# A change to a kernel

A Trainium2 kernel in raw Bass. Each change is traced through the code before it is run; then its result is given, and at the end why.

## The inputs

The reference program's inputs, by name, type and shape:

~~~text
x: float32 [8, 112, 512]
ctx_1024: float32 [8, 375, 256]
L0_attn_wq: float32 [512, 512]
L0_attn_wk: float32 [512, 512]
L0_attn_wv: float32 [512, 512]
L0_attn_wo: float32 [512, 512]
L0_xattn_Wq: float32 [512, 2048]
L0_xattn_Wk: float32 [256, 2048]
L0_xattn_Wv: float32 [256, 2048]
L0_xattn_Wo: float32 [2048, 512]
L0_xattn_gq: float32 [128]
L0_xattn_gk: float32 [128]
L0_ffn_gate_w: float32 [8, 512]
L0_ffn_gate_bias: float32 [8]
L0_ffn_shared_gw: float32 [1408, 512]
L0_ffn_shared_dw: float32 [512, 704]
L0_ffn_up_w: float32 [8, 704, 512]
L0_ffn_down_w: float32 [8, 512, 352]
~~~

## The kernel

This version passes the check below. Parts that the changes do not touch are left out, as marked.

~~~python
from contextlib import ExitStack
import concourse.bass as bass
from concourse import mybir
F32 = mybir.dt.float32
F32R = mybir.dt.float32r
U32 = mybir.dt.uint32
ALU = mybir.AluOpType
ACT = mybir.ActivationFunctionType
AX_X = mybir.AxisListType.X
P = 128
BANK = 512
B, T, D = 8, 112, 512
TOK = B * T
DC = D // P
HALF = B // 2
HT = HALF * T
# ... lines 17 to 19 left out
SA_HEADS, SA_DH, WINDOW = 16, 32, 64
# ... lines 21 to 23 left out
XA_HEADS, XA_DH = 16, 128
KV, CD = 375, 256
CC = CD // P
KT_N = 3
KT = KV // KT_N
KVP = KV + 1
PAIRS = XA_HEADS // 2
PW = 2 * XA_DH
# ... lines 32 to 45 stand in the diff
    eng.wait_ge(sem, i * per + n)
def run_slots(eng, slot, head, lag, groups):
# ... lines 48 to 55 left out
def round_high(pool, hi, raw, zero):
    zeros = zero[0:raw.shape[0], 0:1]
    if len(raw.shape) == 3:
        zeros = zeros.unsqueeze(2)
    return pool.tensor_tensor(hi, raw, zeros.broadcast_to(list(raw.shape)), ALU.add)
def three_products(pe, out, st_hi, st_lo, mv_hi, mv_lo, first, last):
    pe.matmul(out, st_hi, mv_hi, start=first, stop=False)
    pe.matmul(out, st_lo, mv_hi, start=False, stop=False)
    return pe.matmul(out, st_hi, mv_lo, start=False, stop=last)
def layer_norm_stages(env, sem, x, rows, tiles, groups=1):
    st, mv, rstd, half = env["ln_stats"], env["ln_mv"], env["ln_rstd"], env["neg_half"]
    ends = [tiles * (g + 1) // groups for g in range(groups)]
    def stat(dve, t):
        dve.bn_stats(st[0:rows, t, :], x[0:rows, t, :]).then_inc(sem["ln_stat"], 1)
        dve.wait_ge(sem["ln_stat"], t + 1)
        dve.bn_aggr(mv[0:rows, t, :], st[0:rows, t, :]).then_inc(sem["ln_mean"], 1)
    def power(pool, g):
# ... lines 73 to 75 left out
        pool.tensor_scalar(part, mv[0:rows, start:end, 1], LN_EPS, None, ALU.add).then_inc(sem["ln_eps"], 1)
        pool.wait_ge(sem["ln_eps"], g + 1)
        pool.tensor_tensor(part, part, half[0:rows, start:end], ALU.pow).then_inc(sem["ln_pow"], 1)
# ... lines 79 to 83 left out
def turn_stages(nc, env, sem, norm_done, banks):
    resid, hi, lo, ident = env["resid"], env["xT_hi"], env["xT_lo"], env["ident"]
    n = len(banks)
    views = [bank[:, 0:DC * P].rearrange("p (c t) -> p c t", c=DC) for bank in banks]
# ... lines 88 to 94 left out
    def high(act, t):
        act.wait_ge(sem["turned"], t + 1)
        act.copy(hi[:, :, t * P:(t + 1) * P], views[t % n]).then_inc(sem["turn_hi"], 1)
    def low(dve, t):
# ... lines 99 to 109 left out
def land_views(nc):
    def views(user, wanted):
        with ExitStack() as es:
            return {n: es.enter_context(nc.sbuf_tensor(f"{user}_{n}", [P] + shape, dt))[:] for n, shape, dt in wanted}
    v = views("land_xa", [("ctx", [B, 2 * CC, KV], F32R), ("wk_raw", [CC, PW], F32),
                          ("wk_hi", [CC, PW], F32R), ("wk_lo", [CC, PW], F32R), ("wq_raw", [DC, PW], F32),
                          ("wq_hi", [DC, PW], F32R), ("wq_lo", [DC, PW], F32R)])
# ... lines 117 to 124 stand in the diff
    wanted = [("qT_hi", [2, TOK], F32R), ("qT_lo", [2, TOK], F32R), ("q_sq", [2, HT], F32), ("k_sq", [KT_N * PW], F32),
              ("k_hat", [KT_N * PW], F32), ("kT_place", [2 * 2 * KVP], F32), ("nat_raw", [2, KT_N * CD], F32)]
    with ExitStack() as es:
        v = {n: es.enter_context(nc.sbuf_tensor("front_" + n, [P] + shape, dt))[:] for n, shape, dt in wanted}
        for n, shape in (("front_banks", [2, BANK]), ("k01_ps", [BANK])):
            v[n] = es.enter_context(nc.psum_tensor("front_" + n, [P] + shape, F32))[:]
        return v
def expert_views(nc):
    F, E, NB = F32, EXPERTS, SLOT_TILES
    pad = 2 * 2 * TOK + 2 * HT + 2 * 2 * KVP + 2 * KT_N * PW - 2 * HC * TOK - 4 * HT
    front = [("h_hi", [HC, TOK], F32R), ("h_lo", [HC, TOK], F32R), ("silu_g", [2, HT], F), ("h_full", [2, HT], F), ("pad", [pad], F),
# ... lines 136 to 138 left out
    blocks = [("x_nat", [2, D], F), ("xb_hi", [D], F32R), ("xb_lo", [D], F32R),
# ... lines 140 to 143 left out
              ("ends", [E], F), ("starts", [E], F), ("passed", [NB, E], F), ("owner_f", [NB], F), ("owner", [NB], U32),
              ("slots_f", [2 * TILES], F), ("slots", [2 * TILES], U32)]
# ... lines 146 to 152 stand in the diff
                v.setdefault(n, es.enter_context(nc.psum_tensor(f"ex_{raw}_{n}", [P] + shape, F32))[:])
    v["logitsT"] = v["logitsT"][0:2 * E]
    v["gate_hi"], v["gate_lo"] = v["gate_hl"][:, :, 0], v["gate_hl"][:, :, 1]
    return v
def self_attention(nc, env, xT, x, ctxT, wvT, w_quads, w_pairs, ctx_nat, gains):
    N = QUADS * B
    LOWEST = -3.0e38
    resid, xT_hi, xT_lo, ident = env["resid"], env["xT_hi"], env["xT_lo"], env["ident"]
    ctx, wv_hi, wv_lo = env["ctx"], env["wv_hi"], env["wv_lo"]
    SPAN = HALF + 1
    with ExitStack() as es:
        def sb(name, shape, dt=F32):
# ... lines 165 to 171 left out
        xT_raw = sb("xT_raw", [P, DC, TOK])
# ... lines 173 to 182 left out
        y_ps = ps("y_ps", [P, BANK])
        proj_ps = ps("proj_ps", [P, BANK])
        names = """x_loaded ctx_loaded wo_loaded xT_hi_done xT_lo_done wv_hi_done wv_lo_done consts_set ctx_hi_done ctx_lo_done
            wo_hi_done wo_lo_done v_ready v_copied proj_ready proj_copied scores_ready max_ready shifted_done
# ... lines 187 to 193 stand in the diff
        turn, turn_high, turn_low = turn_stages(nc, env, sem, sem["ln_done"], [proj_ps])
        block = es.enter_context(nc.Block())
        k_view = scores_ps[0:KT, 1:1 + KT_N, 0:PW]
        q_view = [scores_ps[:, 0, 0:HT], probsT_ps[:, 0:HT]]
# ... lines 198 to 203 left out
        PROJ_SLOTS = {0: (4, 7), 1: (7, 10), 2: (10, 15), 3: (15, 16)}
        ctx_slots = {7: 0, 11: 1, 15: 2, 19: 3, 27: 4, 29: 5}
        wo_slots = {3: 0, 4: 1, 5: 2, 6: 3}
        def wait(eng, name, n):
            if n > 0:
                eng.wait_ge(sem[name], n)
# ... lines 210 to 215 left out
        def copies_in(s):
            first, last = PROJ_SLOTS.get(s - 1, (0, 0))
            late = [last - 1] if last > first else []
            first, last = PROJ_SLOTS.get(s, (0, 0))
# ... lines 220 to 222 left out
        def places(buf, q, b):
# ... lines 224 to 226 left out
            at = b % HALF
# ... lines 228 to 231 left out
        def tile_cols(t):
            at = t * P - (HALF * T if t >= HALF else 0)
# ... lines 234 to 244 left out
        def ctx_part(k):
            half, b = divmod(k, HALF)
            return ctx_raw[:, :, b * KV:(b + 1) * KV], half
        @block.sync
        def _(sp):
            def load_w(w, q):
                wait(sp, w + "_lo_done", q - 1)
                sp.dma_start(w_raw[:, q % 2, WHICH[w], :], w_quads[q, :, WHICH[w], :]).then_inc(sem[f"{w}_{q % 2}_loaded"], 16)
# ... lines 253 to 259 stand in the diff
            load_w("wk", 1)
# ... lines 261 to 265 left out
            sp.dma_start(wo_raw, w_quads[:, :, 2, :].rearrange("q p n -> p q n")).then_inc(sem["wo_loaded"], 16)
            sp.dma_start(resid[:], x).then_inc(sem["x_loaded"], 16)
            sp.wait_ge(sem["xT_lo_done"], 2 * DC)
            sp.dma_start(ctx_raw, ctxT[:, :, 0:HALF * KV]).then_inc(sem["ctx_loaded"], 16)
            sp.wait_ge(sem["wo_lo_done"], QUADS)
            sp.dma_start(env["wk_raw"].rearrange("p a n -> p (a n)"), w_pairs[0, :, 4 * PW:6 * PW]).then_inc(first["wk_loaded"], 16)
            sp.dma_start(env["wq_raw"].rearrange("p a n -> p (a n)"), w_pairs[0, :, 0:4 * PW]).then_inc(first["wq_loaded"], 16)
            sp.dma_start(env["gain_in"][:], gains).then_inc(first["gains_loaded"], 16)
            sp.wait_ge(sem["ctx_lo_done"], HALF)
            sp.dma_start(ctx_raw, ctxT[:, :, HALF * KV:B * KV]).then_inc(sem["ctx_loaded"], 16)
            sp.wait_ge(sem["exp_done"], N)
            sp.dma_start(env["nat_raw"][0:KT, 0], ctx_nat[0, :, 0, :]).then_inc(first["nat_raw_0_loaded"], 16)
        @block.gpsimd
        def _(pool):
            pool.memset(ident[:], 0.0).then_inc(sem["consts_set"], 1)
            pool.memset(mask[:], 0.0).then_inc(sem["consts_set"], 1)
            pool.memset(env["neg_half"][:], -0.5).then_inc(sem["consts_set"], 1)
            pool.memset(env["ones"][:], 1.0).then_inc(sem["consts_set"], 1)
            pool.memset(env["zero"][:], 0.0).then_inc(sem["consts_set"], 1)
            pool.memset(env["sum_eps"][:], XA_DH * RMS_EPS).then_inc(sem["consts_set"], 1)
            pool.wait_ge(sem["consts_set"], 6)
            pool.affine_select(out=ident[:], in_=ident[:], compare_op=ALU.not_equal, fill=1.0, base=0,
                               pattern=[[-1, P]], channel_multiplier=1).then_inc(sem["consts_set"], 1)
            pool.affine_select(out=mask[0:T], in_=mask[0:T], compare_op=ALU.is_ge, fill=MASKED, base=WINDOW // 2,
                               pattern=[[0, QUAD], [-1, T]], channel_multiplier=1).then_inc(sem["consts_set"], 1)
            def power(t):
# ... lines 292 to 295 left out
                pool.tensor_tensor(part, part, half[:, t:t + 1], ALU.pow).then_inc(sem["ln_pow"], 1)
# ... lines 297 to 336 left out
            for k in (6, 7):
                part, _ = ctx_part(k)
# ... lines 339 to 342 left out
        def _(act):
            def split_hi(w, q):
                wait(act, f"{w}_{q % 2}_loaded", 16 * (q // 2 + 1))
                if q >= 2:
                    wait(act, "proj_ready", all_proj(q - 2))
                act.copy(qk_hi[:, q % 2, WHICH[w], :], w_raw[:, q % 2, WHICH[w], :]).then_inc(sem[w + "_hi_done"], 1)
            def copy_projection(n):
# ... lines 350 to 352 left out
                act.copy((qT, kT)[k][:, q, g * HT:(g + 1) * HT], src).then_inc(sem["proj_copied"], 1)
            def copy_values(b):
                wait(act, "v_ready", b + 1)
                wait(act, "o_ready", QUADS * (b - 2))
                act.copy(V[0:T, b % 3, :], proj_ps[0:T, :]).then_inc(sem["v_copied"], 1)
# ... lines 358 to 366 stand in the diff
                act.copy(wv_hi[:, c, :], wv_raw[:, c, :]).then_inc(sem["wv_hi_done"], 1)
# ... lines 368 to 378 left out
            def outputs_high(u):
                b, q = divmod(u, QUADS)
                wait(act, "o_ready", u + 1)
                if b >= HALF:
                    wait(act, "y_ready", QUADS * (b - 3) + q - 3)
                act.copy(places(oT_hi, q, b), o_copies(u)).then_inc(sem["oT_hi_done"], 1)
            def copy_probsT(u):
                wait(act, "probsT_ready", u + 1)
                wait(act, "o_ready", u - 1)
                act.copy(probsT[0:T, u % 2, :], probsT_ps[0:T, 0:QUAD * T]).then_inc(sem["probsT_copied"], 1)
            def context_high(k):
# ... lines 390 to 393 left out
                act.copy(ctx[:, k, 0:CC, :], part).then_inc(sem["ctx_hi_done"], 1)
            def queries_out(h):
                act.wait_ge(first["q_ready"], h + 1)
                act.activation(qT_hi[:, h, 0:HT], q_view[h], ACT.Copy, scale=env["gain"][:, 0:1]).then_inc(first["q_hi_done"], 1)
# ... lines 398 to 447 left out
        def _(dve):
# ... lines 449 to 494 left out
            def context_low(k):
                part, _ = ctx_part(k)
# ... lines 497 to 562 left out
        def _(pe):
# ... lines 564 to 576 left out
            def values(b, chunks):
# ... lines 578 to 581 left out
                cols = slice(b * T, (b + 1) * T)
                for c in chunks:
                    wait(pe, "wv_lo_done", c + 1)
                    mm = three_products(pe, proj_ps[0:T, :], xT_hi[:, c, cols], xT_lo[:, c, cols],
# ... lines 586 to 591 stand in the diff
                for n in range(4):
                    wait(pe, "xT_lo_done", 2 * c + PROJ[n][1] + 1)
                    mm = project(scores_ps[:, n], n, c, c == 0, c == DC - 1)
# ... lines 595 to 601 stand in the diff
                wait(pe, "max_ready", QUAD * u)
                cols = slice(b * T, (b + 1) * T)
                for r in range(QUAD):
                    rows = slice(r * SA_DH, (r + 1) * SA_DH)
                    mm = pe.matmul(scores_ps[0:T, r, 0:T], qT[rows, q, cols], kT[rows, q, cols], start=True, stop=True)
# ... lines 607 to 623 left out
            def output_product(u):
# ... lines 625 to 631 left out
                three_products(pe, y_ps[:], oT_hi[:, q, tile_cols(t)], oT_lo[:, q, tile_cols(t)], wo_part(qk_hi, q),
                               wo_part(qk_lo, q), q == 0, q == QUADS - 1).then_inc(sem["y_ready"], 1)
# ... lines 634 to 692 left out
            for t in range(2):
                cols = slice(t * KT, (t + 1) * KT)
                for c in range(CC):
                    mm = three_products(pe, env["k01_ps"][0:KT, t * PW:(t + 1) * PW], ctx[:, 1, c, cols], ctx[:, 1, CC + c, cols],
# ... lines 697 to 707 stand in the diff
    ctx = env["ctx"]
    norm, ahead = env["cross_norm"], env["ex_first"]
    ln_stat, ln_power, ln_apply = layer_norm_stages(env, norm, resid, P, TILES, groups=TILES)
    with ExitStack() as es:
        def sb(name, shape, dt=F32):
            return es.enter_context(nc.sbuf_tensor("xa_" + name, shape, dt))
        def ps(name, shape):
            return es.enter_context(nc.psum_tensor("xa_" + name, shape, F32))
        v = expert_views(nc)
# ... lines 717 to 726 stand in the diff
        top_w, total, mix, over, run = v["top_w"], v["total"], v["mix"], v["over"], v["run"]
        n_tiles, ends, starts, passed = v["n_tiles"], v["ends"], v["starts"], v["passed"]
        owner_f, owner, slots_f, slots = v["owner_f"], v["owner"], v["slots_f"], v["slots"]
        gu_ps, et_ps, ey_ps = v["gu_ps"], v["et_ps"], v["ey_ps"]
        sb("front", [P, FRONT])
# ... lines 732 to 755 left out
        y_ps = ps("y_ps", [P, BANK])
# ... lines 757 to 761 left out
        sem = {n: es.enter_context(nc.semaphore("xa_" + n)) for n in names}
        sem.update(env["xa_first"])
# ... lines 764 to 768 left out
        names_x += [f"x_{k}_loaded" for k in range(2)] + [f"y_{k}_stored" for k in range(2)]
        names_x += [f"scattered_{t}" for t in range(TILES)]
        names_x += [f"got_{k}" for k in range(2 * TILES)]
        xs = {n: es.enter_context(nc.semaphore("ex_" + n)) for n in names_x + LN_SEMS}
        xs.update(env["ex_first"])
# ... lines 774 to 779 stand in the diff
            return 0 if u == 0 else TILES + u - 1
        SPARE = (LAST_U - 2) % RING
        def got_at(n):
            return got[:, n, :] if n < 6 else raw[SPARE][:, (n - 6) * D:(n - 5) * D]
# ... lines 784 to 787 left out
        def split_hi(pool, i, q, name, raw, hi, done, per, count):
            hold(pool, sem[name + "_loaded"], i, 16, 16 * (q + 1))
            hold(pool, sem[done], i, per, count)
            round_high(pool, hi[:], raw[:], env["zero"]).then_inc(sem[name + "_hi_done"], 1)
        def split_lo(dve, i, q, name, raw, hi, lo):
            hold(dve, sem[name + "_hi_done"], i, 1, q + 1)
            dve.tensor_tensor(lo[:], raw[:], hi[:].bitcast(F32), ALU.subtract).then_inc(sem[name + "_lo_done"], 1)
# ... lines 795 to 815 left out
        def joined_cols(j):
            at = j % HALF * 2 * T
# ... lines 818 to 827 left out
        def _(sp):
# ... lines 829 to 840 left out
            def load_weights(q, name):
                raw, cols = {name: (raw, cols) for raw, name, cols in loads}[name]
                if not isinstance(q, int) or q > 0:
                    sp.wait_ge(sem[name + "_lo_done"], q)
                sp.dma_start(raw[:, :, :].rearrange("p a n -> p (a n)"), w_pairs[q, :, cols]).then_inc(sem[name + "_loaded"], 16)
# ... lines 846 to 864 left out
            sp.dma_start(gate_w, gateT).then_inc(xs["gate_loaded"], 16)
            sp.dma_start(gate_b, gate_bias.partition_broadcast(P)).then_inc(xs["gate_loaded"], 16)
            sp.wait_ge(sem["nat_1_stored"], 16 * HALF)
            load_nat(1, 0, B + 1)
            sp.wait_ge(xs["consts_set"], 1)
# ... lines 870 to 882 left out
            sp.dma_start(raw[0][:, UP], w_units[UNIT_A, :, UP]).then_inc(xs["up_0_loaded"], 16)
            load_nat(2, 0, N - B + 2)
            sp.wait_ge(sem["k_ready"], 2 * (N - B + 3))
            sp.dma_start(raw[0][:, DOWN], w_units[UNIT_A, :, DOWN]).then_inc(xs["down_0_loaded"], 16)
            for u in range(N - B + 3, N):
                load_nat(u % B, 0, u)
            def load_up(u, unit):
                if u == RING:
                    sp.wait_ge(xs["up_lo_v"], 2)
# ... lines 892 to 908 stand in the diff
                    sp.wait_ge(xs["xb_turned"], j - 1)
                sp.dma_start(x_nat[:, j % 2, :], sorted_x[j * P:(j + 1) * P, :]).then_inc(xs[f"x_{j % 2}_loaded"], 16)
            def store_y(j):
                sp.wait_ge(xs["y_taken"], TILES + j + 1)
                sp.dma_start(sorted_y[j * P:(j + 1) * P, :], y_sb[:, j % 2, :]).then_inc(xs[f"y_{j % 2}_stored"], 16)
            for u in (1, 2):
                unit = unit_of(u)
# ... lines 916 to 939 left out
        def _(pool):
# ... lines 941 to 971 left out
            def slot(s, i):
# ... lines 973 to 1001 left out
                if s == B + 2:
                    pool.memset(y_sb[:, 0, :], 0.0).then_inc(xs["consts_set"], 1)
# ... lines 1004 to 1014 left out
            query_scale(0, 0, HALF)
# ... lines 1016 to 1024 stand in the diff
                ln_apply(pool, t)
# ... lines 1026 to 1034 left out
            pool.memset(h_blk[:, HID:HPAD], 0.0).then_inc(xs["consts_set"], 1)
# ... lines 1036 to 1038 left out
            for t in range(TILES):
                for k in range(2):
                    at = k * TILES + t
# ... lines 1042 to 1047 left out
            for n in range(GATHERS):
                t, k = divmod(n, 2)
                at = k * TILES + t
                pool.indirect_dma_start(got_at(n), None, sorted_y,
                                        bass.IndirectOffsetOnAxis(ap=slots[:, at:at + 1], axis=0)).then_inc(xs[f"got_{n}"], 16)
# ... lines 1053 to 1055 left out
        def _(act):
            def queries_out(i, p):
# ... lines 1058 to 1061 left out
                act.activation(q_sq[:, h, :], y_ps[:, 0:HT], ACT.Square).then_inc(sem["q_sq_done"], 1)
            def slot(s, i):
# ... lines 1064 to 1083 left out
                if 0 <= u < B:
                    act.wait_ge(sem[f"nat_raw_{u % 2}_loaded"], 16 * (u // 2 + 1))
# ... lines 1086 to 1088 left out
                    act.copy(nat[0:KT, u % 2, 0], nat_raw[0:KT, u % 2]).then_inc(sem["nat_hi_done"], 1)
                u = s - 2
                if 0 <= u < N:
                    hold(act, sem["probsT_ready"], i, B, u + 1)
                    hold(act, sem["c_ready"], i, B, u)
                    act.copy(probsT_hi[0:KT], turn_ps[0:KT, :, 0:KT_N * T]).then_inc(sem["probsT_hi_done"], 1)
# ... lines 1095 to 1104 left out
                if j is not None:
                    hold(act, sem["o_ready"], i, HALF, j + 1)
                    hold(act, sem["y_ready"], i, TILES, TILES * (j // HALF - 1) + min(2 * (j % HALF) + 2, TILES))
                    act.copy(oT_hi[:, :, joined_cols(j)], o_view).then_inc(sem["oT_hi_done"], 1)
# ... lines 1109 to 1111 left out
                if s in (N - 4, N - 3):
                    act.wait_ge(xs["up_0_loaded"], 16)
                    act.wait_ge(sem["k_ready"], 2 * s)
                    for c in (0, 1) if s == N - 4 else (2, 3):
                        act.copy(up_hi[:, c, :], raw[0][:, c * CHUNK:(c + 1) * CHUNK]).then_inc(xs["up_hi_done"], 1)
            act.wait_ge(sem["gain_ready"], 1)
            run_slots(act, slot, HEAD, 0, PAIRS)
            def up_high(u):
# ... lines 1120 to 1144 stand in the diff
                    act.wait_ge(xs["up_ready"], UPS + j)
                act.copy(xb_hi[:], et_ps[:, 0, :]).then_inc(xs["xb_hi_done"], 1)
            def context_high(u):
# ... lines 1148 to 1150 left out
                act.copy(cT_hi[:, :, :, u % 2 * T:(u % 2 + 1) * T], c_view).then_inc(sem["cT_hi_done"], 1)
            def probs_high(u):
                act.wait_ge(sem["probsT_ready"], u + 1)
                act.wait_ge(sem["c_ready"], u)
                act.copy(probsT_hi[0:KT], turn_ps[0:KT, :, 0:KT_N * T]).then_inc(sem["probsT_hi_done"], 1)
            def output_high(j, view):
                act.wait_ge(sem["o_ready"], j + 1)
                act.copy(oT_hi[:, :, joined_cols(j)], view).then_inc(sem["oT_hi_done"], 1)
# ... lines 1159 to 1161 left out
            act.copy(kT_hi[:, :, 0:KV], turn_ps[:, :, 0:KV]).then_inc(sem["kT_hi_done"], 1)
# ... lines 1163 to 1175 left out
            act.wait_ge(sem["y_ready"], TILES * (PAIRS - 1) + TILES - 2)
# ... lines 1177 to 1211 left out
        def _(dve):
# ... lines 1213 to 1219 left out
            def square_sum(i, s, second):
# ... lines 1221 to 1223 left out
                at = KT_N * T if second else KVP
# ... lines 1225 to 1248 left out
                    hold(dve, sem["y_ready"], i, TILES, tiles_by(u))
# ... lines 1250 to 1311 left out
            first_square_sums()
# ... lines 1313 to 1321 stand in the diff
                if j >= 1:
                    dve.wait_ge(xs["up_ready"], UPS + j)
# ... lines 1324 to 1330 stand in the diff
                count[0] += 1
# ... lines 1332 to 1374 left out
            def weigh():
# ... lines 1376 to 1380 left out
                step(dve.reciprocal(total[:, 1, :], total[:, 0, :]))
# ... lines 1382 to 1401 stand in the diff
                dve.wait_ge(xs["y_ready"], n + 1)
                if base == 0:
                    dve.wait_ge(xs[f"scattered_{t}"], 32)
                if base > 0:
                    dve.wait_ge(xs["combined"], 2 * t + 2)
                dve.tensor_tensor(resid[:, t, :], resid[:, t, :], ey_ps[:, n % 2, :], ALU.add).then_inc(xs["y_taken"], 1)
            def take(j):
                n = TILES + j
                dve.wait_ge(xs["y_ready"], n + 1)
# ... lines 1411 to 1414 left out
                dve.tensor_copy(y_sb[:, j % 2, :], ey_ps[:, n % 2, :]).then_inc(xs["y_taken"], 1)
# ... lines 1416 to 1436 left out
            def add(t, bank):
                dve.wait_ge(sem["y_ready"], TILES * (PAIRS - 1) + t + 1)
# ... lines 1439 to 1527 left out
        def _(pe):
# ... lines 1529 to 1544 left out
            def turn_squares(i, s, second):
# ... lines 1546 to 1548 left out
                at, b = KT_N * T if second else KVP, m % 2 * 2 + second
# ... lines 1550 to 1591 left out
            def slot(s, i):
# ... lines 1593 to 1599 left out
                if 0 <= u < N:
# ... lines 1601 to 1604 left out
                    for h in range(2):
                        for t in range(KT_N):
                            at = (2 * t + h) * XA_DH
# ... lines 1608 to 1620 left out
                        mm.then_inc(sem["y_ready"], 1)
# ... lines 1622 to 1688 left out
            def places():
# ... lines 1690 to 1695 left out
                              picked[:, t, :].unsqueeze(1).broadcast_to([P, later, E]), start=False, stop=(t == TILES - 2))
                pe.matmul(et_ps[:, 1, 0:TILES * E], every[:], picked[:].rearrange("p t e -> p (t e)"), start=True,
# ... lines 1698 to 1712 stand in the diff
                mm.then_inc(xs["up_ready"], 1)
            def dense_down(unit, t, base):
                n = base + t
                if t == 0:
                    pe.wait_ge(xs["down_lo_done"], unit + 1)
                    pe.wait_ge(xs["h_lo_done"], unit * UPS + HC)
                if t == HT // P:
                    pe.wait_ge(xs["h_lo_done"], unit * UPS + UPS)
# ... lines 1721 to 1730 stand in the diff
                if j >= 1:
                    pe.wait_ge(xs["xb_lo_done"], j)
                for c in range(DC):
                    mm = pe.transpose(et_ps[:, 0, c * P:(c + 1) * P], x_nat[:, j % 2, c * P:(c + 1) * P], ident[:])
                mm.then_inc(xs["xb_turned"], 1)
            def block_up(j):
# ... lines 1737 to 1741 left out
                for d in range(DC):
                    x_hi, x_lo = xb_hi[:, d * P:(d + 1) * P], xb_lo[:, d * P:(d + 1) * P]
                    for half in range(2):
                        w = slice(half * HID, (half + 1) * HID)
                        w_lo = slice(d * CHUNK + half * HID, d * CHUNK + (half + 1) * HID)
# ... lines 1747 to 1756 left out
            def block_down(j):
                u, n = j + 1, TILES + j
                pe.wait_ge(xs["hT_done"], j + 1)
                pe.wait_ge(xs[f"down_{u % RING}_loaded"], 16 * (u // RING + 1))
# ... lines 1761 to 1765 left out
                mm.then_inc(xs["y_ready"], 1)
# ... lines 1767 to 1771 left out
                mm.then_inc(sem["y_ready"], 1)
# ... lines 1773 to 1784 left out
            for h in range(2):
                for t in range(KT_N):
                    at = (2 * t + h) * XA_DH
# ... lines 1788 to 1842 left out
            pe.wait_ge(xs["consts_set"], 2)
            for j in range(NB):
# ... lines 1845 to 1848 left out
                    dense_down(0, TILES - 1, 0)
# ... lines 1850 to 1857 stand in the diff
            block_down(NB - 1)
            for k in range(1, UPS):
# ... lines 1860 to 1866 stand in the diff
    with ExitStack() as es:
        def sb(name, shape, dt=F32):
            return es.enter_context(nc.sbuf_tensor(name, shape, dt))
        env = {
            "resid": sb("resid", [P, TILES, D]),
            "xT_hi": sb("xT_hi", [P, DC, TOK], F32R),
            "xT_lo": sb("xT_lo", [P, DC, TOK], F32R),
            "ident": sb("ident", [P, P]),
            "neg_half": sb("neg_half", [P, 8]),
            "ones": sb("ones", [P, 2]),
            "zero": sb("zero", [P, 1]),
            "ln_stats": sb("ln_stats", [P, B, 6]),
            "ln_mv": sb("ln_mv", [P, B, 2]),
            "ln_rstd": sb("ln_rstd", [P, B]),
        }
        env["gain_in"], env["gain"] = sb("gain_in", [P, 2]), sb("gain", [P, 1])
        env.update(land_views(nc))
        sb("land", [P, LAND_XA])
        for n in ("k_ss", "k_ms", "k_inv", "sum_eps"):
            env[n] = sb(n, [P, 2 * KT_N])
        env.update(front_views(nc))
# ... lines 1888 to 1894 stand in the diff
    from concourse.bass_utils import run_bass_kernel_spmd
    a = {k: np.asarray(v) for k, v in inputs.items()}
    def chunks(w):
        return w.reshape(w.shape[0] // P, P, w.shape[1]).transpose(1, 0, 2)
# ... lines 1899 to 1901 left out
    for q in range(QUADS):
        rows = slice(q * P, (q + 1) * P)
# ... lines 1904 to 1906 left out
    for q in range(PAIRS):
        cols = slice(q * PW, (q + 1) * PW)
        pairs.append(np.concatenate([chunks(a["L0_xattn_Wq"][:, cols]).reshape(P, -1),
                                     chunks(a["L0_xattn_Wk"][:, cols]).reshape(P, -1),
                                     chunks(a["L0_xattn_Wv"][:, cols]).reshape(P, -1),
                                     chunks(a["L0_xattn_Wo"][cols]).reshape(P, -1)], axis=1))
    shared_gw, shared_dw = a["L0_ffn_shared_gw"], a["L0_ffn_shared_dw"]
    def unit(up, down):
# ... lines 1915 to 1924 stand in the diff
        "ctxT": chunks(ctx.reshape(B * KV, CD).T),
        "ctx_nat": ctx.reshape(B // 2, 2, KT_N, KT, CD).transpose(0, 3, 1, 2, 4).reshape(B // 2, KT, 2, KT_N * CD),
        "wvT": chunks(a["L0_attn_wv"].T),
        "w_quads": np.stack(quads),
        "w_pairs": np.stack(pairs),
        "gains": np.stack([a["L0_xattn_gq"], a["L0_xattn_gk"]], axis=1),
# ... lines 1931 to 1936 stand in the diff
    aps = [nc.dram_tensor(k, v.shape, mybir.dt.from_np(v.dtype), kind="ExternalInput").ap() for k, v in arrays.items()]
    out = nc.dram_tensor("out", (B, T, D), F32, kind="ExternalOutput").ap()
    decoder_layer(nc, *aps, out)
    r = run_bass_kernel_spmd(nc, [arrays], core_ids=[0])
    return r.results[0]["out"]
~~~

## The check

Each version is built for the chip and then run in the instruction-level simulator with its race detector on. The run must end, and the outputs must be finite and agree with the reference within bounds. A version can fail by a data race, a semaphore race, a deadlock, NaN or inf, wrong values, a read of memory that it has not written, or a refusal by the build. The simulator fills memory that was never written with NaN and refuses most reads of bytes that still belong to an earlier tile.

## Change 1, to the kernel above

~~~diff
--- before.py
+++ after.py
@@ -32,14 +32,17 @@
 XA_SCALE = float(XA_DH) ** -0.5
 EXPERTS, HID, SHARED = 8, 352, 704
 UNITS_E = EXPERTS + SHARED // HID
-HID_TILES = [(0, P), (P, P), (2 * P, HID - 2 * P)]
-HC = len(HID_TILES)
+HC = -(-HID // P)
 UPS = 2 * HC
 TILES = TOK // P
 UNIT_W = DC * 2 * HID + HC * D
 CHUNK = 2 * HID
 SLOT_TILES = 2 * TOK // P + EXPERTS - 1
 HPAD = HC * P
+WIDE = 2 * HPAD
+WIDE_W = DC * WIDE + HC * D
+HALF_P = P // 2
+FIRST_HID = SHARED - HPAD
 def hold(eng, sem, i, per, n):
     if isinstance(i, int) and i * per + n <= 0:
         return
@@ -117,8 +120,9 @@
     v.update(views("land_sa", [("pad", [LAND_CTX], F32), ("w_raw", [2, 2, D], F32), ("wv_raw", [DC, D], F32)]))
     v.update(views("land_wv", [("half", [LAND_CTX // 2], F32), ("wv_hi", [DC, D], F32R), ("wv_lo", [DC, D], F32R)]))
     v.update(views("land_low", [("low_0", [UNIT_W], F32R)]))
-    v.update(views("land_ex", [("raw_0", [UNIT_W], F32), ("up_hi", [DC, CHUNK], F32R), ("up_lo", [DC, CHUNK], F32R),
+    v.update(views("land_ex", [("raw_0", [UNIT_W], F32), ("up_wide", [DC, WIDE], F32R), ("up_lo", [DC, CHUNK], F32R),
                                ("down_hi", [HC * D], F32R), ("down_lo", [HC * D], F32R), ("got", [6, D], F32)]))
+    v["up_hi"] = v["up_wide"][:, :, 0:CHUNK]
     return v
 FRONT = 2 * 2 * TOK + 2 * HT + 2 * KT_N * PW
 def front_views(nc):
@@ -146,7 +150,7 @@
     v = {}
     for raw, dt in (("raw", F32), ("low", F32R)):
         with ExitStack() as es:
-            for n, shape, kind in front + [(raw, [2, UNIT_W], dt)] + blocks:
+            for n, shape, kind in front + [(raw, [2, WIDE_W], dt)] + blocks:
                 part = es.enter_context(nc.sbuf_tensor(f"ex_{raw}_{n}", [P] + shape, kind))[:]
                 v.setdefault(n, part)
             for n, shape in (("gu_ps", [2, 2, BANK]), ("et_ps", [2, BANK]), ("ey_ps", [2, BANK])):
@@ -187,7 +191,7 @@
             sum_ready exp_done inv_ready probs_done probsT_ready probsT_copied o_ready oT_hi_done oT_lo_done y_ready
             y_added""".split() + LN_SEMS + TURN_SEMS
         names += [f"{w}_{what}" for w in ("wq", "wk") for what in ("0_loaded", "1_loaded", "hi_done", "lo_done")]
-        names += [f"{array}_{c}_loaded" for array in ("wv", "xT") for c in range(DC)]
+        names += [f"wv_{c}_loaded" for c in range(DC)] + [f"xT_{c}_{g}_loaded" for c in range(DC) for g in range(2)]
         sem = {n: es.enter_context(nc.semaphore("sa_" + n)) for n in names}
         first = env["xa_first"]
         st, mv, rstd, half = env["ln_stats"], env["ln_mv"], env["ln_rstd"], env["neg_half"]
@@ -253,7 +257,9 @@
             load_w("wq", 0)
             load_w("wk", 0)
             for c in range(DC):
-                sp.dma_start(xT_raw[:, c, :], xT[:, c, :]).then_inc(sem[f"xT_{c}_loaded"], 16)
+                for g in range(2):
+                    cols = slice(g * HT, (g + 1) * HT)
+                    sp.dma_start(xT_raw[:, c, cols], xT[:, c, cols]).then_inc(sem[f"xT_{c}_{g}_loaded"], 16)
             for c in range(DC):
                 sp.dma_start(wv_raw[:, c, :], wvT[:, c, :]).then_inc(sem[f"wv_{c}_loaded"], 16)
             load_w("wq", 1)
@@ -358,9 +364,9 @@
             split_hi("wq", 0)
             split_hi("wk", 0)
             for c in range(DC):
-                wait(act, f"xT_{c}_loaded", 16)
                 for g in range(2):
                     cols = slice(g * HT, (g + 1) * HT)
+                    wait(act, f"xT_{c}_{g}_loaded", 16)
                     act.copy(xT_hi[:, c, cols], xT_raw[:, c, cols]).then_inc(sem["xT_hi_done"], 1)
             for c in range(DC):
                 wait(act, f"wv_{c}_loaded", 16)
@@ -586,6 +592,9 @@
                                         wv_hi[:, c, :], wv_lo[:, c, :], c == 0, c == DC - 1)
                 if c == DC - 1:
                     mm.then_inc(sem["v_ready"], 1)
+            wait(pe, "consts_set", 8)
+            for _ in range(11):
+                pe.matmul(y_ps[:, 0:P], ident[:], ident[:], start=True, stop=True)
             wait(pe, "wq_lo_done", 1)
             wait(pe, "wk_lo_done", 1)
             for c in range(DC):
@@ -595,7 +604,6 @@
                     if c == DC - 1:
                         mm.then_inc(sem["proj_ready"], 1)
             values(0, range(DC))
-            wait(pe, "consts_set", 8)
             def scores(u):
                 b, q = divmod(u, QUADS)
                 wait(pe, "proj_copied", max(4, proj_done(q, b // HALF)))
@@ -697,11 +705,11 @@
                                         env["wk_hi"][:, c, :], env["wk_lo"][:, c, :], c == 0, c == CC - 1)
             mm.then_inc(first["k_ready"], 1)
     return sorted(handle.num for handle in sem.values())
-def cross_and_experts(nc, env, w_pairs, ctx_nat, ctx_split, gateT, gate_bias, w_units, sorted_x, sorted_y, out, ended):
+def cross_and_experts(nc, env, w_pairs, ctx_nat, ctx_split, gateT, gate_bias, w_units, w_last, sorted_x, sorted_y, out, ended):
     LAG, HEAD = 5, B + 4
     N = PAIRS * B
     E, NB = EXPERTS, SLOT_TILES
-    UNIT_A, UNIT_B = EXPERTS, EXPERTS + 1
+    UNIT_A = EXPERTS
     LAST_U = NB + 1
     RING = 3
     resid, xT_hi, xT_lo, ident = env["resid"], env["xT_hi"], env["xT_lo"], env["ident"]
@@ -717,10 +725,11 @@
         h_hi, h_lo, silu_g, h_full, y_sb = v["h_hi"], v["h_lo"], v["silu_g"], v["h_full"], v["y_sb"]
         gate_w, gate_b, gate_hi, gate_lo, gate_hl = (v[n] for n in "gate_w gate_b gate_hi gate_lo gate_hl".split())
         before, every, iota_e, level, upto, iota_j = (v[n] for n in "before every iota_e level upto iota_j".split())
+        assert LAST_U % 2 == 0 and LAST_U % RING == 1
         raw = [env["raw_0"], v["raw"][:, 0], v["raw"][:, 1]]
         low = [env["low_0"], v["low"][:, 0], v["low"][:, 1]]
         up_hi, up_lo, down_hi, down_lo, got = (env[n] for n in "up_hi up_lo down_hi down_lo got".split())
-        high = [up_hi, up_lo]
+        high, up_wide = [up_hi, up_lo], env["up_wide"]
         x_nat, xb_hi, xb_lo, h_blk, hT, logitsT = v["x_nat"], v["xb_hi"], v["xb_lo"], v["h_blk"], v["hT"], v["logitsT"]
         score, chosen, onehot, weighed = v["score"], v["chosen"], v["onehot"], v["weighed"]
         picked, slot_of, top_v, top_i, top_f = v["picked"], v["slot_of"], v["top_v"], v["top_i"], v["top_f"]
@@ -774,6 +783,14 @@
         out_stat, out_power, out_apply = layer_norm_stages(env, xs, resid, P, TILES, groups=TILES)
         GATHERS = 2 * TILES
         UP, DOWN = slice(0, DC * CHUNK), slice(DC * CHUNK, UNIT_W)
+        UP_LAST, DOWN_LAST = slice(0, DC * WIDE), slice(DC * WIDE, WIDE_W)
+        def rows_of(unit, c):
+            return slice(HALF_P, P) if (unit, c) == (0, HC - 1) else slice(0, P)
+        def up_cols(u, c):
+            n = WIDE if u == LAST_U else CHUNK
+            return slice(c * n, (c + 1) * n)
+        def high_of(u, c):
+            return up_wide[:, c, :] if u == LAST_U else high[u % 2][:, c, :]
         def ups_before(u):
             return 0 if u == 0 else min(UPS + u - 1, UPS + NB)
         def downs_before(u):
@@ -892,17 +909,23 @@
                     sp.wait_ge(xs["up_lo_g"], 2)
                 if u > RING:
                     sp.wait_ge(xs["up_ready"], ups_before(u - RING + 1))
-                sp.dma_start(raw[u % RING][:, UP], w_units[unit, :, UP]).then_inc(xs[f"up_{u % RING}_loaded"], 16)
+                if u == LAST_U:
+                    sp.dma_start(raw[u % RING][:, UP_LAST], w_last[:, UP_LAST]).then_inc(xs[f"up_{u % RING}_loaded"], 16)
+                else:
+                    sp.dma_start(raw[u % RING][:, UP], w_units[unit, :, UP]).then_inc(xs[f"up_{u % RING}_loaded"], 16)
             def load_down(u, unit):
                 if u == RING:
                     sp.wait_ge(xs["down_lo_done"], 1)
                 if u > RING:
                     sp.wait_ge(xs["y_ready"], downs_before(u - RING + 1))
-                sp.dma_start(raw[u % RING][:, DOWN], w_units[unit, :, DOWN]).then_inc(xs[f"down_{u % RING}_loaded"], 16)
+                if u == LAST_U:
+                    sp.dma_start(raw[u % RING][:, DOWN_LAST], w_last[:, DOWN_LAST]).then_inc(xs[f"down_{u % RING}_loaded"], 16)
+                else:
+                    sp.dma_start(raw[u % RING][:, DOWN], w_units[unit, :, DOWN]).then_inc(xs[f"down_{u % RING}_loaded"], 16)
             sp.wait_ge(xs["owner_ready"], 1)
             def unit_of(u):
                 if u == LAST_U:
-                    return UNIT_B
+                    return None
                 return sp.value_load(owner[0:1, u - 1:u], min_val=0, max_val=EXPERTS - 1)
             def load_x(j):
                 if j >= 2:
@@ -1016,9 +1039,9 @@
             run_slots(pool, slot, HEAD, 0, PAIRS)
             def up_low(u):
                 for c in (2, 3):
-                    cols = slice(c * CHUNK, (c + 1) * CHUNK)
+                    cols = up_cols(u, c)
                     pool.wait_ge(xs["up_hi_done"], DC * u + c + 1)
-                    pool.tensor_tensor(low[u % RING][:, cols], raw[u % RING][:, cols], high[u % 2][:, c, :].bitcast(F32),
+                    pool.tensor_tensor(low[u % RING][:, cols], raw[u % RING][:, cols], high_of(u, c).bitcast(F32),
                                        ALU.subtract).then_inc(xs["up_lo_g"], 1)
             def normalise(t):
                 ln_power(pool, t)
@@ -1120,25 +1143,25 @@
                 act.wait_ge(xs[f"up_{u % RING}_loaded"], 16 * (u // RING + 1))
                 act.wait_ge(xs["up_ready"], ups_before(max(u - 1, 1)))
                 for c in range(DC):
-                    act.copy(high[u % 2][:, c, :], raw[u % RING][:, c * CHUNK:(c + 1) * CHUNK]).then_inc(xs["up_hi_done"], 1)
+                    act.copy(high_of(u, c), raw[u % RING][:, up_cols(u, c)]).then_inc(xs["up_hi_done"], 1)
             def down_high(unit, u):
                 act.wait_ge(xs[f"down_{u % RING}_loaded"], 16 * (u // RING + 1))
                 if unit == 1:
                     act.wait_ge(xs["y_ready"], TILES)
-                act.copy(down_hi, raw[u % RING][:, DOWN]).then_inc(xs["down_hi_done"], 1)
+                act.copy(down_hi, raw[u % RING][:, DOWN_LAST if u == LAST_U else DOWN]).then_inc(xs["down_hi_done"], 1)
             def silu(k, base):
-                m = HID_TILES[k % HC][1]
+                rows = rows_of(min(base, 1), k % HC)
                 act.wait_ge(xs["up_ready"], base + k + 1)
                 if base + k >= 2:
                     act.wait_ge(xs["mul_done"], base + k - 1)
-                act.activation(silu_g[0:m, (base + k) % 2, :], gu_ps[0:m, (base + k) % 2, 0, 0:HT], ACT.Silu).then_inc(xs["silu_done"], 1)
+                act.activation(silu_g[rows, (base + k) % 2, :], gu_ps[0:P - rows.start, (base + k) % 2, 0, 0:HT], ACT.Silu).then_inc(xs["silu_done"], 1)
             def hidden_high(unit, k):
                 g, c = divmod(k, HC)
-                m = HID_TILES[c][1]
+                rows = rows_of(unit, c)
                 act.wait_ge(xs["mul_done"], k + 1 if unit == 0 else UPS + NB + k + 1)
                 if unit == 1 and k == 0:
                     act.wait_ge(xs["y_ready"], TILES)
-                act.copy(h_hi[0:m, c, g * HT:(g + 1) * HT], h_full[0:m, k % 2, :]).then_inc(xs["h_hi_done"], 1)
+                act.copy(h_hi[rows, c, g * HT:(g + 1) * HT], h_full[rows, k % 2, :]).then_inc(xs["h_hi_done"], 1)
             def block_x(j):
                 act.wait_ge(xs["xb_turned"], j + 1)
                 if j >= 1:
@@ -1313,9 +1336,9 @@
             run_slots(dve, slot, HEAD, 0, PAIRS)
             def up_low(u, *chunks):
                 for c in chunks or (0, 1):
-                    cols = slice(c * CHUNK, (c + 1) * CHUNK)
+                    cols = up_cols(u, c)
                     dve.wait_ge(xs["up_hi_done"], DC * u + c + 1)
-                    dve.tensor_tensor(low[u % RING][:, cols], raw[u % RING][:, cols], high[u % 2][:, c, :].bitcast(F32),
+                    dve.tensor_tensor(low[u % RING][:, cols], raw[u % RING][:, cols], high_of(u, c).bitcast(F32),
                                       ALU.subtract).then_inc(xs["up_lo_v"], 1)
             def block_low(j):
                 dve.wait_ge(xs["xb_hi_done"], j + 1)
@@ -1324,7 +1347,7 @@
                 dve.tensor_tensor(xb_lo[:], et_ps[:, 0, :], xb_hi[:].bitcast(F32), ALU.subtract).then_inc(xs["xb_lo_done"], 1)
             def down_low(unit, u):
                 dve.wait_ge(xs["down_hi_done"], unit + 1)
-                dve.tensor_tensor(down_lo, raw[u % RING][:, DOWN], down_hi.bitcast(F32),
+                dve.tensor_tensor(down_lo, raw[u % RING][:, DOWN_LAST if u == LAST_U else DOWN], down_hi.bitcast(F32),
                                   ALU.subtract).then_inc(xs["down_lo_done"], 1)
             count = [0]
             def step(ins):
@@ -1382,20 +1405,19 @@
                 for k in range(2):
                     step(dve.tensor_tensor(mix[:, k, :], top_w[:, k, :], total[:, 1, :], ALU.mult))
             def gated(k, base):
-                m = HID_TILES[k % HC][1]
+                rows = rows_of(min(base, 1), k % HC)
                 n = base + k
                 dve.wait_ge(xs["silu_done"], n + 1)
                 shared = k if base == 0 else UPS + k
                 if shared >= 2:
                     dve.wait_ge(xs["h_lo_done"], shared - 1)
-                dve.tensor_tensor(h_full[0:m, k % 2, :], silu_g[0:m, n % 2, :], gu_ps[0:m, n % 2, 1, 0:HT],
+                dve.tensor_tensor(h_full[rows, k % 2, :], silu_g[rows, n % 2, :], gu_ps[rows, n % 2, int(rows.start == 0), 0:HT],
                                   ALU.mult).then_inc(xs["mul_done"], 1)
             def hidden_low(unit, k):
                 g, c = divmod(k, HC)
-                m = HID_TILES[c][1]
-                cols = slice(g * HT, (g + 1) * HT)
+                rows, cols = rows_of(unit, c), slice(g * HT, (g + 1) * HT)
                 dve.wait_ge(xs["h_hi_done"], unit * UPS + k + 1)
-                dve.tensor_tensor(h_lo[0:m, c, cols], h_full[0:m, k % 2, :], h_hi[0:m, c, cols].bitcast(F32),
+                dve.tensor_tensor(h_lo[rows, c, cols], h_full[rows, k % 2, :], h_hi[rows, c, cols].bitcast(F32),
                                   ALU.subtract).then_inc(xs["h_lo_done"], 1)
             def add_shared(t, base):
                 n = base + t
@@ -1698,15 +1720,14 @@
                           stop=True).then_inc(xs["places_ready"], 1)
             def dense_up(k, base, w_hi, w_lo, between=None):
                 g, c = divmod(k, HC)
-                at, m = HID_TILES[c]
                 n = base + k
                 if n >= 2:
                     pe.wait_ge(xs["mul_done"], n - 1)
                 cols = slice(g * HT, (g + 1) * HT)
-                for half in range(2):
-                    w = slice(half * HID + at, half * HID + at + m)
+                for half in range(1 if (base, c) == (0, HC - 1) else 2):
+                    w = slice((2 * c + half) * P, (2 * c + half + 1) * P)
                     for d in range(DC):
-                        mm = three_products(pe, gu_ps[0:m, n % 2, half, 0:HT], w_hi[:, d, w], w_lo[:, d, w],
+                        mm = three_products(pe, gu_ps[:, n % 2, half, 0:HT], w_hi[:, d, w], w_lo[:, d, w],
                                             xT_hi[:, d, cols], xT_lo[:, d, cols], d == 0, d == DC - 1)
                         if between is not None and (half, d) == (1, 1):
                             between()
@@ -1721,10 +1742,10 @@
                 if n >= 2:
                     pe.wait_ge(xs["y_taken"], n - 1)
                 cols = slice(t * P, (t + 1) * P)
-                for c, (_, m) in enumerate(HID_TILES):
-                    w = slice(c * D, (c + 1) * D)
-                    mm = three_products(pe, ey_ps[:, n % 2, :], h_hi[0:m, c, cols], h_lo[0:m, c, cols],
-                                        down_hi[0:m, w], down_lo[0:m, w], c == 0, c == HC - 1)
+                for c in range(HC):
+                    w, rows = slice(c * D, (c + 1) * D), rows_of(unit, c)
+                    mm = three_products(pe, ey_ps[:, n % 2, :], h_hi[rows, c, cols], h_lo[rows, c, cols],
+                                        down_hi[rows, w], down_lo[rows, w], c == 0, c == HC - 1)
                 mm.then_inc(xs["y_ready"], 1)
             def turn_block(j):
                 pe.wait_ge(xs[f"x_{j % 2}_loaded"], 16 * (j // 2 + 1))
@@ -1850,8 +1871,8 @@
                 else:
                     block_down(j - 1)
                 turn_hidden(j)
-            last_hi = high[LAST_U % 2]
-            last_lo = low[LAST_U % RING][:, UP].rearrange("p (a n) -> p a n", a=DC)
+            last_hi = up_wide
+            last_lo = low[LAST_U % RING][:, UP_LAST].rearrange("p (a n) -> p a n", a=DC)
             pe.wait_ge(xs["up_lo_v"], 2 * (LAST_U + 1))
             pe.wait_ge(xs["up_lo_g"], 2 * (LAST_U + 1))
             dense_up(0, UPS + NB, last_hi, last_lo)
@@ -1860,7 +1881,7 @@
                 dense_up(k, UPS + NB, last_hi, last_lo)
             for t in range(TILES):
                 dense_down(1, t, TILES + NB)
-def decoder_layer(nc, xT, x, ctxT, ctx_nat, wvT, w_quads, w_pairs, gains, gateT, gate_bias, w_units, out):
+def decoder_layer(nc, xT, x, ctxT, ctx_nat, wvT, w_quads, w_pairs, gains, gateT, gate_bias, w_units, w_last, out):
     sorted_x = nc.dram_tensor("sorted_x", (SLOT_TILES * P, D), F32, kind="Internal").ap()
     sorted_y = nc.dram_tensor("sorted_y", (SLOT_TILES * P, D), F32, kind="Internal").ap()
     ctx_split = nc.dram_tensor("ctx_split", (B // 2, KT, 2, 2, KT_N * CD), F32, kind="Internal").ap()
@@ -1888,7 +1909,7 @@
         for group, wanted in (("cross_norm", LN_SEMS + TURN_SEMS), ("xa_first", XA_FIRST_SEMS), ("ex_first", EX_FIRST_SEMS)):
             env[group] = {n: es.enter_context(nc.semaphore(f"{group}_{n}")) for n in wanted}
         ended = self_attention(nc, env, xT, x, ctxT, wvT, w_quads, w_pairs, ctx_nat, gains)
-        cross_and_experts(nc, env, w_pairs, ctx_nat, ctx_split, gateT, gate_bias, w_units, sorted_x, sorted_y, out, ended)
+        cross_and_experts(nc, env, w_pairs, ctx_nat, ctx_split, gateT, gate_bias, w_units, w_last, sorted_x, sorted_y, out, ended)
 def kernel(**inputs):
     import numpy as np
     import concourse.bacc as bacc
@@ -1915,10 +1936,15 @@
         tail = np.zeros((HC * P - HID, D), down.dtype)
         return np.concatenate([chunks(up).reshape(P, -1), chunks(np.concatenate([down, tail], axis=0)).reshape(P, -1)], axis=1)
     units = [unit(a["L0_ffn_up_w"][e].T, a["L0_ffn_down_w"][e].T) for e in range(EXPERTS)]
-    for s in range(SHARED // HID):
-        rows = slice(s * HID, (s + 1) * HID)
-        gu = np.concatenate([shared_gw[SHARED:][rows], shared_gw[:SHARED][rows]], axis=0)
-        units.append(unit(gu.T, shared_dw.T[rows]))
+    gate_up = np.stack([shared_gw[SHARED:].T, shared_gw[:SHARED].T], axis=1)
+    def interleaved(rows):
+        return np.concatenate([gate_up[:, :, c:min(c + P, rows.stop)].reshape(D, -1) for c in range(rows.start, rows.stop, P)], axis=1)
+    whole, half = FIRST_HID // P * P, FIRST_HID % P
+    up = np.concatenate([interleaved(slice(0, FIRST_HID)), np.zeros((D, CHUNK - 2 * FIRST_HID), shared_gw.dtype)], axis=1)
+    down = np.concatenate([shared_dw.T[:whole], np.zeros((P - half, D), shared_dw.dtype), shared_dw.T[whole:FIRST_HID]], axis=0)
+    units.append(np.concatenate([chunks(up).reshape(P, -1), chunks(down).reshape(P, -1)], axis=1))
+    last = np.concatenate([chunks(interleaved(slice(FIRST_HID, SHARED))).reshape(P, -1),
+                           chunks(shared_dw.T[FIRST_HID:]).reshape(P, -1)], axis=1)
     arrays = {
         "xT": chunks(x.reshape(TOK, D).T),
         "x_rows": x.reshape(TILES, P, D).transpose(1, 0, 2),
@@ -1931,6 +1957,7 @@
         "gateT": chunks(a["L0_ffn_gate_w"].T),
         "gate_bias": a["L0_ffn_gate_bias"],
         "w_units": np.stack(units),
+        "w_last": last,
     }
     arrays = {"in_" + k: np.ascontiguousarray(v) for k, v in arrays.items()}
     nc = bacc.Bacc("TRN2", target_bir_lowering=False, num_devices=1)
~~~

### Trace

1. The diff, in order:
 - Constants: `HID_TILES` goes. HC = 3, HPAD = 384, WIDE = 768, WIDE_W = 4·768 + 1536 = 4608, HALF_P = 64, FIRST_HID = 320. CHUNK = 704 and UNIT_W = 2816 + 1536 = 4352 stay.
 - `land_views`: `up_hi` becomes a slice of `up_wide`. `expert_views`: `raw`/`low` rows grow to 4608.
 - Self attention: xT loads are split in two halves with eight semaphores; 11 matmuls into `y_ps` are added and the `consts_set` wait moves ahead of them.
 - Helpers: `UP_LAST`, `DOWN_LAST`, `rows_of`, `up_cols`, `high_of`, and an assert.
 - SP: `load_up` and `load_down` take `w_last` when u == LAST_U.
 - Pool, ACT, DVE and PE: new columns for the last unit and new row ranges for the dense units.
 - Host: shared unit A holds 320 hidden rows, `w_last` holds 384.

2. xT halves. The load for (c, g) increments `xT_{c}_{g}_loaded` by 16, and ACT waits on that same name before copying the same columns. Each semaphore has one DMA in flight, so 16 means landed. This closes.

3. Added matmuls. Is `ident` complete? Six memsets and two `affine_select`s give `consts_set` = 8, and the PE waits for 8. The memsets open the Pool block without a wait, so no cycle forms. `y_ps` has its first real product with start set, on the same PE queue; the Trainium skill's PSUM page says matmuls complete in program order. `scores` loses its nearer wait, but the earlier wait for 8 stands on the same queue.

4. Land overlay, in floats. Old `land_ex`: 16128; new: 4352 + 3072 + 2816 + 1536 + 1536 + 3072 = 16384. `land_xa` has 12000 + 1536 + 3072 = 16608, so the new overlay is still the smaller. Does `up_hi` now hit live context? Batch b takes 1500 floats. At s = N-4 = 60, ACT waits `k_ready` ≥ 120, freeing batches 0..3, below 6000. Chunks 0 and 1 end at 4352 + 768 + 704 = 5824. At s = 61 batches 0..4 are free, below 7500; chunk 3 ends at 4352 + 2304 + 704 = 7360. Both fit. `up_lo` is at 7424..10240, first written by `first_low`: chunks 0 and 1 end at 8832 and wait `k_ready` ≥ 124, which frees batches 0..5, below 9000; chunks 2 and 3 end at 10240 and wait `k_ready` ≥ 126, which frees batch 6 too, below 10500. `down_hi` (10240..11776) meets batches 6 and 7 as its old range did, and `down_lo` and `got` meet the same named buffers as before.

5. Expert space. Two slots grow by 256 floats, 2048 bytes in all. The total cannot be formed, because lines 732 to 755 are left out.

6. Unit A, third hidden tile (c = 2). The host puts gate at columns 512..575 and up at 576..639. `dense_up` runs one half with w = 512:640, so the bank has gate on partitions 0..63 and up on 64..127. `silu` reads `gu_ps[0:64]` and writes `silu_g[64:128]`. `gated` reads `silu_g[64:128]` and `gu_ps[64:128, n%2, 0]` after `silu_done`, so ACT and DVE are not in the bank together. It writes `h_full[64:128]`. The down rows are 256 whole, 64 zeros, then 64, so chunk 2 rows 64..127 hold the match. The matmul operands start at partition 64 on both sides. Values agree.

7. `between()` fires at (half, d) == (1, 1), which tile c = 2 of unit A no longer reaches. The calls that pass it are left out; nothing printed shows one for that tile.

8. Last unit. NB = 14 + 7 = 21, LAST_U = 22, 22 % 2 = 0, 22 % 3 = 1: the assert holds. `up_high(22)` writes `up_wide`; its wait is `ups_before(21)` = min(26, 27) = 26, so block u = 20, the previous user of `high[0]`, is done. Tiles use columns up to 768, all loaded. The host chunks 320, 448, 576 are each gate 128 then up 128. This closes.

9. Ring slot 1 for u = 22. Users of `raw[1]` are u = 1, 4, ..., 19, 22. For u = 19, UP is 0:2816 and DOWN is 2816:4352. For u = 22, `UP_LAST` is 0:3072 and `DOWN_LAST` is 3072:4608. So `load_up(22)` writes 2816:3072, the first 256 columns of DOWN of unit 19. Which wait covers the readers of those columns?
 - `load_up` has `if u > RING: sp.wait_ge(xs["up_ready"], ups_before(u - RING + 1))`, which is `ups_before(20)` = 6 + 19 = 25. That is the completion of `block_up(18)` (u = 19), so it frees only its up half.
 - The reader of DOWN is `block_down(18)`: u = 19, waits `down_1_loaded`. `load_down` guards that memory with `y_ready`, `downs_before(u - RING + 1)`, and that wait stands in `load_down(22)`, not in `load_up(22)`.

10. Does another order cover it? The PE loop issues `block_up(j)`, then `block_down(j - 1)`. After `block_up(18)` come `block_down(17)`, `turn_hidden(18)`, `block_up(19)` and only then `block_down(18)`. `up_ready` = 25 is thus reached well before the read. On SP, the earlier `load_down(20)` waits only for the down product of u = 17. `store_y(18)` would wait for `y_taken` ≥ 7 + 19, which does cover it, but its place relative to `load_up(22)` is in left-out lines 916 to 939. `load_x` waits for `xb_turned`, which says nothing of the down product. The printed guards of `load_up` and `load_down` are built to release the two halves separately, and the changed lines add no wait for the bytes that cross the old boundary.

11. The reverse crossing: `load_down(22)` writes 3072:4608, inside old DOWN plus new space, and its own `y_ready` wait covers unit 19. The subtraction into `low[1]` follows the load. Only the 256 columns of step 9 are uncovered.

12. Weighing. The values, row ranges, land overlay and warm-up matmuls hold. The fault expected first is the DMA of `load_up(22)` writing `raw[1]` columns 2816:3072 while `block_down(18)` may still have to read them. The race detector should report it as an unordered write and read. The doubt left is the unseen place of `store_y(18)`, and smaller ones about space and `between`. The forecast is a data race.

Verdict before the run: it fails with a data race (chance of passing: 22 in 100).

### Result

The version failed with a data race.

~~~text
RaceCondition: Single-core race (core 0)
WRITE(ex_raw_raw) without proper synchronization with prior op WRITE(ex_raw_raw) that updates ex_down_1_loaded to 112, but this WRITE only waited on ex_down_1_loaded >= 96 since its last clear or decrement (16 increments before that are not counted). Both are SDMA packets (numbered per (queue, engine) ring, over the whole run, in the order their producers registered them): prior is packets on HWDGE queue of SP (qSPDynamicHW) engines 0,1,2,3,4,5,6,7,8,9,10,11,12,13,14,15 (#213 on engine 0); current is packets on HWDGE queue of SP (qSPDynamicHW) engines 0,1,2,3,4,5,6,7,8,9,10,11,12,13,14,15 (#21 [cut]
Prior Instruction I-3423 :  SP DMACopy out=[dt.float32@ex_raw_raw_set+2816:[[9216, 128], [1, 1536]], R64[SP_bcreg0_lo:SP_bcreg0_hi]] in=[dt.float32@in_w_units_set:R[SP_tmp_3421][[4352, 128], [1, 1536]], R64[SP_bcreg0_lo:SP_bcreg0_hi]] queue=qSPDynamicHW mode=Copy oob_is_err=True cce_op=AluOpType.bypass single_packet=False ant_dge_precooked=True  update:S[ex_down_1_loaded]+=16
Current Instruction I-3463 :  SP DMACopy wait:S[ex_up_ready]>=25 out=[dt.float32@ex_raw_raw_set:[[9216, 128], [1, 3072]]] in=[dt.float32@in_w_last_set:[[4608, 128], [1, 3072]]] queue=qSPDynamicHW mode=Copy oob_is_err=True cce_op=AluOpType.bypass single_packet=False ant_dge_precooked=True  update:S[ex_up_1_loaded]+=16
~~~

## Trying a fix

Step 9 found this. I-3423 is `load_down(19)`, 1536 columns from 2816 (112 = 16·7); I-3463 is `load_up(22)`, 3072 columns from 0, waiting `ex_up_ready` ≥ 25. The message, cut mid-line, names two writes. Starting slot 1's ordinary units 256 columns later makes the DOWN ranges coincide.

~~~diff
--- before.py
+++ after.py
@@ -727,6 +727,7 @@
         before, every, iota_e, level, upto, iota_j = (v[n] for n in "before every iota_e level upto iota_j".split())
         assert LAST_U % 2 == 0 and LAST_U % RING == 1
-        raw = [env["raw_0"], v["raw"][:, 0], v["raw"][:, 1]]
-        low = [env["low_0"], v["low"][:, 0], v["low"][:, 1]]
+        raw = [env["raw_0"], v["raw"][:, 0, WIDE_W - UNIT_W:WIDE_W], v["raw"][:, 1]]
+        low = [env["low_0"], v["low"][:, 0, WIDE_W - UNIT_W:WIDE_W], v["low"][:, 1]]
+        raw_last, low_last = v["raw"][:, 0], v["low"][:, 0]
         up_hi, up_lo, down_hi, down_lo, got = (env[n] for n in "up_hi up_lo down_hi down_lo got".split())
         high, up_wide = [up_hi, up_lo], env["up_wide"]
@@ -790,4 +791,8 @@
             n = WIDE if u == LAST_U else CHUNK
             return slice(c * n, (c + 1) * n)
+        def raw_of(u):
+            return raw_last if u == LAST_U else raw[u % RING]
+        def low_of(u):
+            return low_last if u == LAST_U else low[u % RING]
         def high_of(u, c):
             return up_wide[:, c, :] if u == LAST_U else high[u % 2][:, c, :]
@@ -911,5 +916,5 @@
                     sp.wait_ge(xs["up_ready"], ups_before(u - RING + 1))
                 if u == LAST_U:
-                    sp.dma_start(raw[u % RING][:, UP_LAST], w_last[:, UP_LAST]).then_inc(xs[f"up_{u % RING}_loaded"], 16)
+                    sp.dma_start(raw_last[:, UP_LAST], w_last[:, UP_LAST]).then_inc(xs[f"up_{u % RING}_loaded"], 16)
                 else:
                     sp.dma_start(raw[u % RING][:, UP], w_units[unit, :, UP]).then_inc(xs[f"up_{u % RING}_loaded"], 16)
@@ -920,5 +925,5 @@
                     sp.wait_ge(xs["y_ready"], downs_before(u - RING + 1))
                 if u == LAST_U:
-                    sp.dma_start(raw[u % RING][:, DOWN_LAST], w_last[:, DOWN_LAST]).then_inc(xs[f"down_{u % RING}_loaded"], 16)
+                    sp.dma_start(raw_last[:, DOWN_LAST], w_last[:, DOWN_LAST]).then_inc(xs[f"down_{u % RING}_loaded"], 16)
                 else:
                     sp.dma_start(raw[u % RING][:, DOWN], w_units[unit, :, DOWN]).then_inc(xs[f"down_{u % RING}_loaded"], 16)
@@ -1042,5 +1047,5 @@
                     cols = up_cols(u, c)
                     pool.wait_ge(xs["up_hi_done"], DC * u + c + 1)
-                    pool.tensor_tensor(low[u % RING][:, cols], raw[u % RING][:, cols], high_of(u, c).bitcast(F32),
+                    pool.tensor_tensor(low_of(u)[:, cols], raw_of(u)[:, cols], high_of(u, c).bitcast(F32),
                                        ALU.subtract).then_inc(xs["up_lo_g"], 1)
             def normalise(t):
@@ -1144,10 +1149,10 @@
                 act.wait_ge(xs["up_ready"], ups_before(max(u - 1, 1)))
                 for c in range(DC):
-                    act.copy(high_of(u, c), raw[u % RING][:, up_cols(u, c)]).then_inc(xs["up_hi_done"], 1)
+                    act.copy(high_of(u, c), raw_of(u)[:, up_cols(u, c)]).then_inc(xs["up_hi_done"], 1)
             def down_high(unit, u):
                 act.wait_ge(xs[f"down_{u % RING}_loaded"], 16 * (u // RING + 1))
                 if unit == 1:
                     act.wait_ge(xs["y_ready"], TILES)
-                act.copy(down_hi, raw[u % RING][:, DOWN_LAST if u == LAST_U else DOWN]).then_inc(xs["down_hi_done"], 1)
+                act.copy(down_hi, raw_of(u)[:, DOWN_LAST if u == LAST_U else DOWN]).then_inc(xs["down_hi_done"], 1)
             def silu(k, base):
                 rows = rows_of(min(base, 1), k % HC)
@@ -1339,5 +1344,5 @@
                     cols = up_cols(u, c)
                     dve.wait_ge(xs["up_hi_done"], DC * u + c + 1)
-                    dve.tensor_tensor(low[u % RING][:, cols], raw[u % RING][:, cols], high_of(u, c).bitcast(F32),
+                    dve.tensor_tensor(low_of(u)[:, cols], raw_of(u)[:, cols], high_of(u, c).bitcast(F32),
                                       ALU.subtract).then_inc(xs["up_lo_v"], 1)
             def block_low(j):
@@ -1348,5 +1353,5 @@
             def down_low(unit, u):
                 dve.wait_ge(xs["down_hi_done"], unit + 1)
-                dve.tensor_tensor(down_lo, raw[u % RING][:, DOWN_LAST if u == LAST_U else DOWN], down_hi.bitcast(F32),
+                dve.tensor_tensor(down_lo, raw_of(u)[:, DOWN_LAST if u == LAST_U else DOWN], down_hi.bitcast(F32),
                                   ALU.subtract).then_inc(xs["down_lo_done"], 1)
             count = [0]
@@ -1873,5 +1878,5 @@
                 turn_hidden(j)
             last_hi = up_wide
-            last_lo = low[LAST_U % RING][:, UP_LAST].rearrange("p (a n) -> p a n", a=DC)
+            last_lo = low_last[:, UP_LAST].rearrange("p (a n) -> p a n", a=DC)
             pe.wait_ge(xs["up_lo_v"], 2 * (LAST_U + 1))
             pe.wait_ge(xs["up_lo_g"], 2 * (LAST_U + 1))
~~~

Ordinary units of slot 1 now hold UP at 256:3072 and DOWN at 3072:4608. Unit 22 writes UP at 0:3072 and DOWN at 3072:4608, so each load meets only bytes that its existing wait frees. No count, wait or space total changes. Left-out uses of `raw[1]` and `low[1]` likely follow the shifted views. The first fault may hide another, notably in the last unit or the earlier overlay; a pass is likelier. Chance of passing: 82 in 100.

The patched version passed the check.

The pass confirms the cause and the shifted views in all. The patch cures the fault: with both DOWN ranges at 3072:4608, `load_up(22)` touches only unit 19's UP and the unused columns before it, so its `up_ready` wait suffices. No wait is added and no overlap is given up. That left-out uses of `raw[1]` and `low[1]` follow the shift was inferred, and the patched version was not run on a chip.

## Why change 1 failed

The rule comes from the code and the message: a load into a ring slot must be ordered after every earlier access to the bytes it covers, the landing of an earlier load included. Before the change `UP` ended at 2816 in every unit and `DOWN` began there, so the separate waits of the two halves sufficed.

A chip would be exposed too (not run): the Trainium skill's DMA page says that a later DMA, even on the same queue, may write before an earlier one has finished writing unless its issue waits for the earlier one's completion. The 256 columns may also be overwritten before `block_down(18)` uses them.

The trace in hindsight. The forecast of a data race was right. Step 9 decided it. Step 12 is false in "The race detector should report it as an unordered write and read": the report names two writes, I-3423 and I-3463. The border crossing is the same for both, and the read by `block_down(18)` is likely a second victim.

Step 10 took the place of `block_up` in the PE loop from left-out lines. It left open where `store_y(18)` stands; the message settles that no such wait came first, since only 96 was known. Steps 5 and 7 leaned on left-out lines; the patched version, with the same tile shapes and calls, passes. The numbers of steps 4, 6 and 8 recount correctly.

To carry over. When a load into a reused slot moves the border between two separately released parts, list each old part that the new range covers and check that the load is ordered, by its own wait or through others, after every earlier access to each one, the landing of its earlier DMA included.
